# Decoder layer pipeline: new step order within a turn, the key/value weighting made its own step, the x2 split moved to GPSIMD

A Trainium2 kernel in raw Bass, reviewed for correctness before it was run.

## The reference

~~~python
import numpy as np
import jax
import jax.numpy as jnp
def _softmax(x, axis=-1):
    return jax.nn.softmax(x, axis=axis)
def _gelu(x):
    return jax.nn.gelu(x, approximate=True)
def _silu(x):
    return jax.nn.silu(x)
def _sigmoid(x):
    return jax.nn.sigmoid(x)
def _layernorm(x, axis=-1, eps=1e-05):
    m = jnp.mean(x, axis=axis, keepdims=True)
    v = jnp.var(x, axis=axis, keepdims=True)
    return (x - m) / jnp.sqrt(v + eps)
def _scatter_add(tgt, idx, src, axis=0):
    return tgt.at[idx].add(src)
def _segment_sum(src, seg, n):
    return jax.ops.segment_sum(src, seg, n)
kernel_name = 'mk_decoder_postln_d1_seqx_r8_25d5a0'
def setup_inputs(seed: int=0):
    np.random.seed(seed)
    _w = jnp.asarray
    def _rec_inputs():
        import jax
        import jax.numpy as jnp
        _rk = jax.random.key(seed)
        x = 7.22e-05 + 1 * jax.random.normal(jax.random.fold_in(_rk, 1), (32, 128, 128), jnp.float32)
        _lenS = 128 - jax.random.randint(jax.random.fold_in(_rk, 7), (32,), 0, max(1, 128 // 4) + 1, jnp.int32)
        _lenS2 = 128 - jax.random.randint(jax.random.fold_in(_rk, 8), (32,), 0, max(1, 128 // 4) + 1, jnp.int32)
        _ctx_1024P = jax.random.normal(jax.random.fold_in(_rk, 11), (32, 16, 128), jnp.float32)
        _ctx_1024c = jax.random.dirichlet(jax.random.fold_in(_rk, 511), 0.3 * jnp.ones((16,), jnp.float32), (32, 128))
        _ctx_1024t = jnp.einsum('bsk,bkd->bsd', _ctx_1024c, _ctx_1024P)
        _ctx_1024t = _ctx_1024t * jax.lax.rsqrt(jnp.mean(jnp.square(_ctx_1024t)) + 1e-12) * 0.953939
        ctx_1024 = 4.13588e-05 + 0.999923 * (_ctx_1024t + 0.3 * jax.random.normal(jax.random.fold_in(_rk, 611), (32, 128, 128), jnp.float32))
        return (x, ctx_1024)
    x, ctx_1024 = _rec_inputs()
    def _L0_attn_setup():
        import jax, jax.numpy as jnp
        import numpy as np
        NUM_LANDMARKS = 64
        key = jax.random.key(seed)
        ks = jax.random.split(key, 4)
        B, S, D = (4, 512, 128)
        init = 0.02
        return {'hidden_states': jax.random.normal(ks[0], (B, S, D), dtype=jnp.float32), 'Wq': jax.random.normal(ks[1], (D, D), dtype=jnp.float32) * init, 'bq': jnp.zeros((D,), dtype=jnp.float32), 'Wk': jax.random.normal(ks[2], (D, D), dtype=jnp.float32) * init, 'bk': jnp.zeros((D,), dtype=jnp.float32), 'Wv': jax.random.normal(ks[3], (D, D), dtype=jnp.float32) * init, 'bv': jnp.zeros((D,), dtype=jnp.float32)}
    _L0_attn_all = _L0_attn_setup()
    _L0_attn_in = {k: v for k, v in _L0_attn_all.items() if k in ('Wq', 'bq', 'Wk', 'bk', 'Wv', 'bv')}
    del _L0_attn_all
    def _L0_xattn_setup():
        import jax, jax.numpy as jnp
        import numpy as np
        D_MODEL = 128
        N_HEADS = 16
        HEAD_DIM = D_MODEL // N_HEADS
        key = jax.random.key(seed)
        ks = jax.random.split(key, 6)
        B, S = (4, 256)
        query = jax.random.normal(ks[0], (B, S, D_MODEL), dtype=jnp.float32)
        key_value = jax.random.normal(ks[1], (B, S, D_MODEL), dtype=jnp.float32)
        scale = 1.0 / np.sqrt(D_MODEL)
        Wq = jax.random.normal(ks[2], (D_MODEL, D_MODEL), dtype=jnp.float32) * scale
        Wk = jax.random.normal(ks[3], (D_MODEL, D_MODEL), dtype=jnp.float32) * scale
        Wv = jax.random.normal(ks[4], (D_MODEL, D_MODEL), dtype=jnp.float32) * scale
        Wo = jax.random.normal(ks[5], (D_MODEL, D_MODEL), dtype=jnp.float32) * scale
        return {'query': query, 'key_value': key_value, 'Wq': Wq, 'Wk': Wk, 'Wv': Wv, 'Wo': Wo}
    _L0_xattn_all = _L0_xattn_setup()
    _L0_xattn_in = {k: v for k, v in _L0_xattn_all.items() if k in ('Wq', 'Wk', 'Wv', 'Wo')}
    del _L0_xattn_all
    def _L0_ffn_setup():
        import jax, jax.numpy as jnp
        import numpy as np
        B, S, D, H, O, E, K = (4, 256, 128, 256, 128, 8, 2)
        key = jax.random.key(seed)
        ks = jax.random.split(key, 8)
        x = jax.random.normal(ks[0], (B, S, D), dtype=jnp.float32)
        gate_w = jax.random.uniform(ks[1], (E, D), dtype=jnp.float32, minval=-1, maxval=1) * np.sqrt(6.0 / D)
        gate_b = jnp.zeros((E,), dtype=jnp.float32)
        w1 = jax.random.uniform(ks[2], (E, D, H), dtype=jnp.float32, minval=-1, maxval=1) * np.sqrt(6.0 / D)
        b1 = jnp.zeros((E, H), dtype=jnp.float32)
        w2 = jax.random.uniform(ks[3], (E, H, O), dtype=jnp.float32, minval=-1, maxval=1) * np.sqrt(6.0 / H)
        b2 = jnp.zeros((E, O), dtype=jnp.float32)
        return {'x': x, 'gate_w': gate_w, 'gate_b': gate_b, 'w1': w1, 'b1': b1, 'w2': w2, 'b2': b2}
    _L0_ffn_all = _L0_ffn_setup()
    _L0_ffn_in = {k: v for k, v in _L0_ffn_all.items() if k in ('gate_w', 'gate_b', 'w1', 'b1', 'w2', 'b2')}
    del _L0_ffn_all
    return {'x': x, 'ctx_1024': ctx_1024, 'L0_attn_Wq': _L0_attn_in['Wq'], 'L0_attn_bq': _L0_attn_in['bq'], 'L0_attn_Wk': _L0_attn_in['Wk'], 'L0_attn_bk': _L0_attn_in['bk'], 'L0_attn_Wv': _L0_attn_in['Wv'], 'L0_attn_bv': _L0_attn_in['bv'], 'L0_xattn_Wq': _L0_xattn_in['Wq'], 'L0_xattn_Wk': _L0_xattn_in['Wk'], 'L0_xattn_Wv': _L0_xattn_in['Wv'], 'L0_xattn_Wo': _L0_xattn_in['Wo'], 'L0_ffn_gate_w': _L0_ffn_in['gate_w'], 'L0_ffn_gate_b': _L0_ffn_in['gate_b'], 'L0_ffn_w1': _L0_ffn_in['w1'], 'L0_ffn_b1': _L0_ffn_in['b1'], 'L0_ffn_w2': _L0_ffn_in['w2'], 'L0_ffn_b2': _L0_ffn_in['b2']}
def reference(x, ctx_1024, L0_attn_Wq, L0_attn_bq, L0_attn_Wk, L0_attn_bk, L0_attn_Wv, L0_attn_bv, L0_xattn_Wq, L0_xattn_Wk, L0_xattn_Wv, L0_xattn_Wo, L0_ffn_gate_w, L0_ffn_gate_b, L0_ffn_w1, L0_ffn_b1, L0_ffn_w2, L0_ffn_b2):
    import jax
    import jax.numpy as jnp
    def _L0_attn_ref(hidden_states, Wq, bq, Wk, bk, Wv, bv):
        import jax, jax.numpy as jnp
        import numpy as np
        NUM_LANDMARKS = 64
        B, S, D = hidden_states.shape
        L = NUM_LANDMARKS
        q = hidden_states @ Wq + bq
        k = hidden_states @ Wk + bk
        v = hidden_states @ Wv + bv
        q = jax.nn.softmax(q, axis=-1)
        k = jax.nn.softmax(k, axis=-1)
        k_landmarks = k.reshape(B, L, S // L, D).mean(axis=2)
        kernel_1 = jnp.einsum('bqd,bkd->bqk', q, k_landmarks)
        kernel_2 = jnp.einsum('bkd,bld->bkl', k_landmarks, k)
        kernel_3 = k * v
        mid = jnp.einsum('bkl,bld->bkd', kernel_2, kernel_3)
        output = jnp.einsum('bqk,bkd->bqd', kernel_1, mid)
        return output
    def _L0_xattn_ref(query, key_value, Wq, Wk, Wv, Wo):
        import jax, jax.numpy as jnp
        import numpy as np
        D_MODEL = 128
        N_HEADS = 16
        HEAD_DIM = D_MODEL // N_HEADS
        B, S, _ = query.shape
        H, Dh = (N_HEADS, HEAD_DIM)
        q = (query @ Wq.T).reshape(B, S, H, Dh).transpose(0, 2, 1, 3)
        k = (key_value @ Wk.T).reshape(B, S, H, Dh).transpose(0, 2, 1, 3)
        v = (key_value @ Wv.T).reshape(B, S, H, Dh).transpose(0, 2, 1, 3)
        scale = Dh ** (-0.5)
        scores = jnp.einsum('bhqd,bhkd->bhqk', q, k) * scale
        causal = jnp.tril(jnp.ones((S, S), dtype=bool))
        scores = jnp.where(causal, scores, -jnp.inf)
        attn = jax.nn.softmax(scores, axis=-1)
        out = jnp.einsum('bhqk,bhkd->bhqd', attn, v)
        out = out.transpose(0, 2, 1, 3).reshape(B, S, H * Dh)
        return out @ Wo.T
    def _L0_ffn_ref(x, gate_w, gate_b, w1, b1, w2, b2):
        import jax, jax.numpy as jnp
        import numpy as np
        B, S, D, H, O, E, K = (4, 256, 128, 256, 128, 8, 2)
        logits = jnp.einsum('bsd,ed->bse', x, gate_w) + gate_b
        probs = jax.nn.softmax(logits, axis=-1)
        topk_vals, topk_idx = jax.lax.top_k(probs, K)
        h = jax.nn.relu(jnp.einsum('bsd,edh->bseh', x, w1) + b1)
        expert_out = jnp.einsum('bseh,eho->bseo', h, w2) + b2
        sel = jnp.take_along_axis(expert_out, topk_idx[..., None], axis=2)
        return jnp.sum(sel * topk_vals[..., None], axis=2)
    x = _layernorm(x + _L0_attn_ref(x, L0_attn_Wq, L0_attn_bq, L0_attn_Wk, L0_attn_bk, L0_attn_Wv, L0_attn_bv), axis=-1)
    x = _layernorm(x + _L0_xattn_ref(x, ctx_1024, L0_xattn_Wq, L0_xattn_Wk, L0_xattn_Wv, L0_xattn_Wo), axis=-1)
    x = _layernorm(x + _L0_ffn_ref(x, L0_ffn_gate_w, L0_ffn_gate_b, L0_ffn_w1, L0_ffn_b1, L0_ffn_w2, L0_ffn_b2), axis=-1)
    return x
_drawn_inputs = setup_inputs
def setup_inputs(seed=0):
    import zlib
    import numpy as np
    out = dict(_drawn_inputs(seed))
    spreads = {'L0_attn_bq': (0.0, 2.0),
     'L0_attn_bk': (0.0, 2.0),
     'L0_attn_bv': (0.0, 0.8),
     'L0_ffn_gate_b': (0.0, 0.1),
     'L0_ffn_b1': (0.0, 0.1),
     'L0_ffn_b2': (0.0, 0.1)}
    factors = {'L0_attn_Wq': 25.324, 'L0_attn_Wk': 8.0, 'L0_attn_Wv': 8.0}
    for name, (base, spread) in spreads.items():
        noise = np.random.default_rng([zlib.crc32(name.encode()), seed]).standard_normal(out[name].shape)
        drawn = base * np.exp(spread * noise) if base else spread * noise
        out[name] = jnp.asarray(drawn.astype(out[name].dtype))
    for name, factor in factors.items():
        out[name] = (out[name] * factor).astype(out[name].dtype)
    return out
~~~

## The kernel before

This version passed the check below.

Parts that the change does not touch are left out, as marked.

~~~python
import concourse.bass as bass
from concourse import mybir
from contextlib import ExitStack
F32 = mybir.dt.float32
BF16 = mybir.dt.bfloat16
F32R = mybir.dt.float32r
ALU = mybir.AluOpType
ACT = mybir.ActivationFunctionType
AX = mybir.AxisListType.X
P = 128
EPS = 1e-5
MASKED = -1e30
LOWEST = -3e38
def decoder_layer(nc, x, x_t, ctx_t, w_qkv, b_qkv, xwq_t, xwk_t, xwv_t, xwo_t, gate_t, gate_b, w1, b1, w2, b2, out):
    NB, S, D = x.shape
    E, _, HID = w1.shape
    GB = 2
    T = GB * S
    NG = NB // GB
    NH, DH = 16, 8
    NJ = NH // 2
    QUADS = NH // 4
    UNITS = GB * QUADS
    LAG = 2
    SCALE = float(DH) ** -0.5
    NHB = HID // P
    K_OUT = 32
    Q_PART = [0, 0, 0, 1, 1, 2]
    K_PART = [0, 1, 2, 0, 1, 0]
    TERMS = len(Q_PART)
    PAIR = 2 * DH
    M_ROW = TERMS * PAIR
    NMR = NJ * GB
    N_FILLS = 9
    HALVED = 6
    OUTS = E + GB - 1
    OUT_BY = [e + (GB - 1) * (e > HALVED) for e in range(E)]
    assert D == P and S == P and NHB == 2 and M_ROW + 6 <= P
    with ExitStack() as ctx:
        def sb(name, shape, dt=F32):
            return ctx.enter_context(nc.sbuf_tensor(name, shape, dt))
        def sem(name):
            return ctx.enter_context(nc.semaphore(name))
# ... lines 44 to 102 left out
        x2 = sb("x2", [P, GB, D])
        x2T = sb("x2T", [P, T])
        x2_hi = sb("x2_hi", [P, T], F32R)
        x2_lo = sb("x2_lo", [P, T], F32R)
        lg = sb("lg", [P, GB, 2 * E])
        top = sb("top", [P, GB, 8])
# ... lines 109 to 117 left out
        gT = sb("gT", [P, GB, S])
        hs = sb("hs", [P, 2, NHB, T])
        acc = sb("acc", [P, 2, GB, D])
        o_s = sb("o_s", [P, GB, D])
        stats = [sb(f"stats{n}", [P, GB, 6]) for n in range(3)]
        mv = [sb(f"mv{n}", [P, GB, 2]) for n in range(3)]
        veps = [sb(f"veps{n}", [P, GB]) for n in range(3)]
        rstd = [sb(f"rstd{n}", [P, GB]) for n in range(3)]
        W = [ctx.enter_context(nc.psum_tensor(f"W{n}", [P, 512], F32)) for n in range(5)]
        HB = [ctx.enter_context(nc.psum_tensor(f"HB{n}", [P, 512], F32)) for n in range(2)]
        YB = ctx.enter_context(nc.psum_tensor("YB", [P, 512], F32))
        const_step, dve_set, consts_ready = sem("const_step"), sem("dve_set"), sem("consts_ready")
        bias_in, bias_step, bias_ready = sem("bias_in"), sem("bias_step"), sem("bias_ready")
        attn_w_in, xattn_w_in, expert_w_in = sem("attn_w_in"), sem("xattn_w_in"), sem("expert_w_in")
        w1_hi_done, w1_lo_done = sem("w1_hi_done"), sem("w1_lo_done")
        x_in, xT_in, cT_in, q_in, k_in, m_in = (sem(n) for n in ("x_in", "xT_in", "cT_in", "q_in", "k_in", "m_in"))
        gateb_in_stores = sem("gateb_in_stores")
        qkv_ps, mk_ps, eqT_ps, gh_ps, r_ps, attn_ps = (sem(n) for n in ("qkv_ps", "mk_ps", "eqT_ps", "gh_ps", "r_ps", "attn_ps"))
        x1T_ps, kq_ps, v_ps = (sem(n) for n in ("x1T_ps", "kq_ps", "v_ps"))
        s_ps, mT_ps, st_ps, av_ps, oo_ps, onT_ps, y_ps = (sem(n) for n in ("s_ps", "mT_ps", "st_ps", "av_ps", "oo_ps", "onT_ps", "y_ps"))
        x2T_ps, lg_ps, gT_ps, b2_ps, h_ps, ye_ps = (sem(n) for n in ("x2T_ps", "lg_ps", "gT_ps", "b2_ps", "h_ps", "ye_ps"))
        e_done, mk_done, eqT_done, r_done, x1T_done = (sem(n) for n in ("e_done", "mk_done", "eqT_done", "r_done", "x1T_done"))
        p1_done, p2_done, exp_done, oT_done, onT_done, mT_done = (sem(n) for n in ("p1_done", "p2_done", "exp_done", "oT_done", "onT_done", "mT_done"))
        x2T_done, x2_hi_done, eg_done, gT_done, h_done = (sem(n) for n in ("x2T_done", "x2_hi_done", "eg_done", "gT_done", "h_done"))
        nmax_done, rs1_done, kn_done, kv_done, gh_done, r1_done, x1_done = (
            sem(n) for n in ("nmax_done", "rs1_done", "kn_done", "kv_done", "gh_done", "r1_done", "x1_done"))
        vaug_done, rest_done, p3_done, q_zb_done, nm_done, nm_step = (
            sem(n) for n in ("vaug_done", "rest_done", "p3_done", "q_zb_done", "nm_done", "nm_step"))
        rden_done, on_done, r2_done, x2_done, x2_lo_done = (sem(n) for n in ("rden_done", "on_done", "r2_done", "x2_done", "x2_lo_done"))
        lg_done, top_step, sum_step, gates_done, bias_done = (sem(n) for n in ("lg_done", "top_step", "sum_step", "gates_done", "bias_done"))
        acc_done, o_done = sem("acc_done"), sem("o_done")
        stats_done = [sem(f"stats{n}_done") for n in range(3)]
        mv_done = [sem(f"mv{n}_done") for n in range(3)]
        sel_done = sem("sel_done")
        veps_done = [sem(f"veps{n}_done") for n in range(3)]
        rstd_done = [sem(f"rstd{n}_done") for n in range(3)]
        def wait(eng, s, value):
            if not (isinstance(value, int) and value <= 0):
                eng.wait_ge(s, value)
        def hold(eng, s, value):
            at_least = value if isinstance(value, int) else eng.snap(eng.to_reg(value))
            eng.wait_ge(consts_ready, 1)
            eng.wait_ge(s, at_least)
        def waits(eng, *pairs):
            known = [(s, v if isinstance(v, int) else eng.snap(eng.to_reg(v))) for s, v in pairs]
            for s, v in known:
                wait(eng, s, v)
        def turn(t, par, do):
            def run(step, back, *more):
                if not isinstance(t, int) or 0 <= t - back < NG:
                    do(step, t - back, (par + back) % 2, *more)
            run("project", 0)
            run("score_maxima", 1, 0)
            run("score_maxima", 1, 1)
            run("transpose_x2", 2)
            run("feature_maxima", 0)
            run("score_maxima", 1, 2)
            run("split_x2", 2)
            run("load_next", -1)
            run("score_maxima", 1, 3)
            run("gate_logits", 2)
            run("score_maxima", 1, 4)
            run("hidden", 2, 0)
            run("top_two", 2)
            run("score_maxima", 1, 5)
            run("hidden", 2, 1)
            run("normalise_k", 0)
            run("weigh", 2)
            run("keep_k", 0)
            run("score_maxima", 1, 6)
            run("gates", 2)
            run("expert_out", 2, 0)
            run("gather", 2, 0)
            run("score_maxima", 1, 7)
            run("project_k", 0)
            run("hidden", 2, 2)
            run("split_maxima", 1)
            run("expert_out", 2, 1)
            run("transpose_gates", 2)
            run("landmarks", 0)
            run("send_maxima", 1)
            run("gather", 2, 1)
            run("gate_bias", 2)
            run("first_part", 0, 0)
            run("key_products", 0)
            run("add_bias", 2)
            run("moments_out", 3)
            run("hidden", 2, 3)
            run("combine_products", 0)
            run("other_parts", 0, 0)
            run("norm_out", 3)
            run("expert_out", 2, 2)
            run("gather", 2, 2)
            run("self_output", 0)
            run("load_next_x", -1)
            run("attend", 1, 0)
            run("attend", 1, 1)
            run("deviation_x1", 0)
            run("hidden", 2, 4)
            run("norm_x1", 0)
            run("attend", 1, 2)
            run("expert_out", 2, 3)
            run("gather", 2, 3)
            run("attend", 1, 3)
            run("transpose_x1", 0)
            run("hidden", 2, 5)
            run("attend", 1, 4)
            run("project_q", 0)
            run("expert_out", 2, 4)
            run("first_part", 0, 1)
            run("gather", 2, 4)
            run("attend", 1, 5)
            run("collect", 1, 0)
            run("other_parts", 0, 1)
            run("hidden", 2, 6)
            run("attend", 1, 6)
            run("normalise", 1, 0)
            run("expert_out", 2, 5)
            run("gather", 2, 5)
            run("attend", 1, 7)
            run("transpose_on", 1, 0)
            run("attend", 1, 8)
            run("project_v", 0)
            run("cross_output", 1, 0)
            run("attend", 1, 9)
            run("collect", 1, 1)
            run("spread_q", 0, 0)
            run("hidden", 2, 7)
            run("normalise", 1, 1)
            run("keep_v", 0)
            run("expert_out", 2, 6, 0)
            run("store", 3)
            run("transpose_on", 1, 1)
            run("gather", 2, 6, 0)
            run("expert_out", 2, 6, 1)
            run("gather", 2, 6, 1)
            run("cross_output", 1, 1)
            run("expert_out", 2, 7)
            run("moments_x2", 1)
            run("spread_q", 0, 1)
            run("gather", 2, 7)
            run("norm_x2", 1)
        LOOP = (3, NG - 1)
        def pipeline(eng, do):
            for t in range(LOOP[0]):
                turn(t, t % 2, do)
            with eng.Fori(LOOP[0], LOOP[1] - 1, 2) as t:
                turn(t, LOOP[0] % 2, do)
                turn(t + 1, (LOOP[0] + 1) % 2, do)
            for t in range(LOOP[1], NG + 3):
                turn(t, t % 2, do)
        assert (LOOP[1] - LOOP[0]) % 2 == 0
        block = ctx.enter_context(nc.Block())
        @block.sync
        def _(sp):
            def load_tokens_t(g):
                wait(sp, qkv_ps, g * GB)
                sp.dma_start(xT_s[:, :], x_t[:, bass.ds(g * T, T)]).then_inc(xT_in, 16)
            def load_tokens(g):
                wait(sp, r1_done, g * GB)
                sp.dma_start(x_s[:, :, :], x[bass.ds(g * GB, GB), :, :].rearrange("b s d -> s b d")).then_inc(x_in, 16)
            def load_context(g):
                waits(sp, (v_ps, g), (kq_ps, 2 * g))
                sp.dma_start(cT_s[:, :], ctx_t[:, bass.ds(g * T, T)]).then_inc(cT_in, 16)
            def do(step, g, par, *more):
                if step == "send_maxima":
                    sp.wait_ge(mT_done, g + 1)
                    for n in range(2):
                        sp.dma_start(q_zb[M_ROW + 3 * n:M_ROW + 3 * n + 3, n, :, :, :].rearrange("p j b s -> p (j b s)"),
                                     mT[3 * NMR * n:3 * NMR * (n + 1), :]).then_inc(m_in, 16)
                elif step == "load_next" and not (isinstance(g, int) and g == 0):
                    load_tokens_t(g)
                elif step == "load_next_x" and not (isinstance(g, int) and g == 0):
                    load_tokens(g)
                elif step == "other_parts":
                    q = more[0]
                    if q:
                        waits(sp, (q_zb_done, 2 * g), (p1_done, 2 * g + 2))
                    else:
                        waits(sp, (st_ps, UNITS * (g - 1)), (p1_done, 2 * g + 1))
                    for part, done in ((0, None), (1, p2_done), (2, p3_done)):
                        if done:
                            sp.wait_ge(done, 2 * g + 1 + q)
                        for n in range(TERMS):
                            rows = slice(PAIR * n, PAIR * n + PAIR)
                            if (Q_PART if q else K_PART)[n] == part:
                                dst = q_dn[rows, :, :, :] if q else k_dn[rows, par, :, :, :]
                                sp.dma_start(dst.rearrange("d j b s -> d j (b s)"), parts[:, q, part, :]).then_inc(q_in if q else k_in, 16)
                elif step == "project_v" and not (isinstance(g, int) and g == NG - 1):
                    load_context(g + 1)
            sp.dma_start(wqkv_s[:, :].rearrange("p (w n) -> p w n", w=3), w_qkv.rearrange("w p n -> p w n")).then_inc(attn_w_in, 16)
            load_tokens_t(0)
            load_tokens(0)
# ... lines 311 to 315 left out
            sp.wait_ge(dve_set, 3)
            sp.dma_start(gate_s[:, 0:E], gate_t).then_inc(expert_w_in, 16)
            sp.dma_start(b2_s[0:E, :], b2).then_inc(expert_w_in, 16)
            sp.dma_start(b1_s[:, :, :], b1).then_inc(expert_w_in, 16)
            sp.dma_start(w1_s[:, :, :], w1.rearrange("e d h -> d e h")).then_inc(expert_w_in, 16)
            sp.dma_start(w2_s[:, :, :, :], w2.rearrange("e (n p) o -> p e n o", p=P)).then_inc(expert_w_in, 16)
            sp.wait_ge(consts_ready, 1)
            pipeline(sp, do)
        @block.gpsimd
        def _(pool):
            pool.dma_start(bias_bc[:, :], b_qkv.rearrange("(o n) -> o n", o=1).broadcast_to([P, 3 * D])).then_inc(bias_in, 16)
            pool.dma_start(gateb_s[:, :], gate_b.rearrange("(o n) -> o n", o=1).broadcast_to([P, E])).then_inc(gateb_in_stores, 16)
            for tile, value in ((ident, 0.0), (ident_b, 0.0), (pairs, 0.25), (mask4, 0.0), (m_tmp, 1.0), (par_tmp, 1.0),
                                (eps_s, EPS), (mhalf, -0.5)):
                pool.memset(tile[tuple(slice(None) for _ in tile.shape)], value).then_inc(const_step, 1)
            pool.wait_ge(const_step, 8)
            for m in (ident, ident_b):
                pool.affine_select(out=m[:, :], in_=m[:, :], compare_op=ALU.not_equal, fill=1.0, base=0,
                                   pattern=[[-1, P]], channel_multiplier=1).then_inc(const_step, 1)
            pv = pairs[:, :].rearrange("p (j w) -> p j w", w=2)
            pool.affine_select(out=pv, in_=pv, compare_op=ALU.is_ge, fill=0.0, base=0,
                               pattern=[[-2, P // 2], [0, 2]], channel_multiplier=1).then_inc(const_step, 1)
            pool.affine_select(out=mask4[:, :, :], in_=mask4[:, :, :], compare_op=ALU.is_ge, fill=MASKED, base=0,
                               pattern=[[0, 4], [-1, S]], channel_multiplier=1).then_inc(const_step, 1)
            pool.affine_select(out=m_tmp[:, :], in_=m_tmp[:, :], compare_op=ALU.is_ge, fill=0.0,
                               base=-M_ROW, pattern=[[0, 1]], channel_multiplier=1).then_inc(const_step, 1)
            pool.affine_select(out=par_tmp[:, :], in_=par_tmp[:, :], compare_op=ALU.is_ge, fill=0.0,
                               base=0, pattern=[[-PAIR, P // PAIR]], channel_multiplier=1).then_inc(const_step, 1)
            pool.wait_ge(const_step, 14)
            pool.affine_select(out=pv, in_=pv, compare_op=ALU.is_ge, fill=0.0, base=1,
                               pattern=[[2, P // 2], [0, 2]], channel_multiplier=-1).then_inc(const_step, 1)
            pool.affine_select(out=m_tmp[:, :], in_=m_tmp[:, :], compare_op=ALU.is_ge, fill=0.0,
                               base=M_ROW + 5, pattern=[[0, 1]], channel_multiplier=-1).then_inc(const_step, 1)
            pool.affine_select(out=par_tmp[:, :], in_=par_tmp[:, :], compare_op=ALU.is_ge, fill=0.0,
                               base=DH - 1, pattern=[[PAIR, P // PAIR]], channel_multiplier=-1).then_inc(const_step, 1)
            def inverse_deviation(g, n):
                pool.wait_ge(mv_done[n], g + 1)
                pool.tensor_tensor(veps[n][:, :], mv[n][:, :, 1], eps_s[:, :], ALU.add).then_inc(veps_done[n], 1)
                pool.wait_ge(veps_done[n], g + 1)
                pool.tensor_tensor(rstd[n][:, :], veps[n][:, :], mhalf[:, :], ALU.pow).then_inc(rstd_done[n], 1)
            def do(step, g, par, *more):
                if step == "deviation_x1":
                    inverse_deviation(g, 0)
                elif step == "attend":
                    for u in [more[0] - 1] if 1 <= more[0] <= UNITS else []:
                        hold(pool, exp_done, UNITS * g + u + 1)
                        pool.affine_select(out=at[:, u % 3, :, :], in_=at[:, u % 3, :, :], compare_op=ALU.is_ge, fill=0.0,
                                           base=0, pattern=[[0, 4], [1, S]], channel_multiplier=-1).then_inc(sel_done, 1)
                elif step == "moments_x2":
                    inverse_deviation(g, 1)
                elif step == "moments_out":
                    inverse_deviation(g, 2)
                elif step == "store":
                    hold(pool, o_done, GB * (g + 1))
                    pool.dma_start(out[bass.ds(g * GB, GB), :, :].rearrange("b s d -> s b d"), o_s[:, :, :]).then_inc(gateb_in_stores, 16)
            pipeline(pool, do)
            pool.wait_ge(gateb_in_stores, 16 * (NG + 1))
        @block.scalar
        def _(act):
            def do(step, g, par, *more):
                if step == "hidden":
                    e = more[0]
                    act.wait_ge(h_ps, E * g + e + 1)
                    for n in range(NHB):
                        act.activation(hs[:, e % 2, n, :], HB[e % 2][:, n * T:n * T + T], ACT.Relu, bias=b1_s[:, e, n:n + 1]).then_inc(h_done, 1)
                elif step == "feature_maxima":
                    for b in range(GB):
                        act.wait_ge(nmax_done, GB * g + b + 1)
                        if b == 0:
                            wait(act, eqT_ps, g)
                            wait(act, kv_done, GB * g)
                            wait(act, x1_done, GB * g)
                        for n in range(2):
                            act.activation(eqk[:, b, n, :], W[4 - b][:, n * D:n * D + D], ACT.Exp, bias=nmax1[:, b, n:n + 1],
                                           accum_out=sum1[:, b, n:n + 1]).then_inc(e_done, 1)
                elif step == "transpose_gates":
                    act.wait_ge(gT_ps, g + 1)
                    act.activation(gT[:, :, :], W[2][:, 0:T].rearrange("p (b s) -> p b s", b=GB), ACT.Copy).then_inc(gT_done, 1)
                elif step == "weigh":
                    act.wait_ge(top_step, 7 * g + 6)
                    act.activation(eg[:, :, :], lsh[:, :, :], ACT.Exp).then_inc(eg_done, 1)
                elif step == "keep_k":
                    for b in range(GB):
                        act.wait_ge(rs1_done, GB * g + b + 1)
                        act.activation(kn[:, b, :], eqk[:, b, 1, :], ACT.Copy, scale=rs1[:, b, 1:2]).then_inc(kn_done, 1)
                elif step == "landmarks":
                    act.wait_ge(eqT_ps, g + 1)
                    act.activation(eqT[:, :], W[0][:, 0:T], ACT.Copy).then_inc(eqT_done, 1)
                    act.wait_ge(mk_ps, g + 1)
                    act.activation(mkkv[:, :, 0, :], W[1][:, 0:T].rearrange("p (b d) -> p b d", b=GB), ACT.Copy).then_inc(mk_done, 1)
                elif step == "send_maxima":
                    act.wait_ge(mT_ps, g + 1)
                    act.activation(mT[:, :], W[3][0:2 * 3 * NMR, 0:S // 2].bitcast(BF16), ACT.Copy).then_inc(mT_done, 1)
                elif step == "key_products":
                    act.wait_ge(gh_ps, g + 1)
                    act.activation(gh[:, :, :, :], W[0][:, :].rearrange("p (b n d) -> p b n d", b=GB, n=2), ACT.Copy).then_inc(gh_done, 1)
                elif step == "combine_products":
                    act.wait_ge(r_ps, g + 1)
                    act.activation(r_s[:, :, :], W[1][:, 0:T].rearrange("p (b d) -> p b d", b=GB), ACT.Copy).then_inc(r_done, 1)
                elif step == "transpose_x1":
                    act.wait_ge(x1T_ps, g + 1)
                    act.activation(x1T[:, :], W[4][:, 0:T], ACT.Copy).then_inc(x1T_done, 1)
                elif step == "first_part":
                    q = more[0]
                    act.wait_ge(kq_ps, 2 * g + 1 + q)
# ... lines 421 to 444 left out
                elif step == "transpose_x2":
                    act.wait_ge(x2T_ps, g + 1)
                    act.activation(x2T[:, :], W[2][:, 0:T], ACT.Copy).then_inc(x2T_done, 1)
                    act.activation(x2_hi[:, :], W[2][:, 0:T], ACT.Copy).then_inc(x2_hi_done, 1)
            act.wait_ge(consts_ready, 1)
            act.wait_ge(expert_w_in, 16 * 5)
# ... lines 451 to 453 left out
        def _(pe):
            mm = nc.tensor.matmul
            def do(step, g, par, *more):
                first = isinstance(g, int) and g == 0
                if step == "gate_logits":
                    pe.wait_ge(x2T_done, g + 1)
                    wait(pe, acc_done, GB * E * g)
                    for b in range(GB):
                        last = mm(YB[:, b * P:b * P + P], x2T[:, b * S:b * S + S], gate_s[:, :], start=True, stop=True)
                    last.then_inc(lg_ps, 1)
                elif step == "hidden":
                    e = more[0]
                    if e == 0:
                        pe.wait_ge(x2_hi_done, g + 1)
                        pe.wait_ge(x2_lo_done, g + 1)
                    if e >= 2:
                        pe.wait_ge(h_done, NHB * (E * g + e - 1))
                    for n in range(NHB):
                        block_n = slice(n * P, n * P + P)
                        for w, v in ((w1_lo, x2_hi), (w1_hi, x2_lo), (w1_hi, x2_hi)):
                            last = mm(HB[e % 2][:, n * T:n * T + T], w[:, e, block_n], v[:, :], start=(w is w1_lo), stop=(w is w1_hi and v is x2_hi))
                    last.then_inc(h_ps, 1)
                elif step == "expert_out":
                    e = more[0]
                    pe.wait_ge(h_done, NHB * (E * g + e + 1))
# ... lines 479 to 555 left out
                elif step == "self_output":
# ... lines 557 to 560 left out
                    last.then_inc(attn_ps, 1)
                elif step == "project_k":
                    pe.wait_ge(cT_in, 16 * (g + 1))
                    pe.wait_ge(kv_done, GB * (g + 1))
# ... lines 565 to 567 left out
                elif step == "transpose_x1":
# ... lines 569 to 572 left out
                    last.then_inc(x1T_ps, 1)
                elif step == "project_q":
                    pe.wait_ge(x1T_done, g + 1)
                    mm(W[4][:, T:2 * T], xwq_s[:, :], x1T[:, :], start=True, stop=True).then_inc(kq_ps, 1)
# ... lines 577 to 634 left out
        def _(dve):
# ... lines 636 to 648 left out
            dve.wait_ge(bias_step, 1)
            dve.tensor_tensor(bias_r[:, :], bias_bc[:, :], bias_p[:, 0, :], ALU.subtract).then_inc(bias_step, 1)
            dve.wait_ge(bias_step, 2)
            dve.tensor_copy(bias_p[:, 1, :], bias_r[:, :]).then_inc(bias_step, 1)
            dve.wait_ge(bias_step, 3)
            dve.tensor_tensor(bias_p[:, 2, :], bias_r[:, :], bias_p[:, 1, :], ALU.subtract).then_inc(bias_step, 1)
            dve.tensor_scalar(bias_t[:, 0, :], bias_p[:, 0, :], ident[:, 0:1], None, ALU.mult).then_inc(bias_step, 1)
            dve.wait_ge(bias_step, 5)
# ... lines 657 to 667 left out
            def norm(g, n, src, dst, done):
                dve.wait_ge(rstd_done[n], g + 1)
                for b in range(GB):
                    dve.tensor_scalar(dst[:, b, :], src[:, b, :], mv[n][:, b, 0:1], rstd[n][:, b:b + 1], ALU.subtract, ALU.mult).then_inc(done, 1)
            def do(step, g, par, *more):
                if step == "gate_logits":
# ... lines 674 to 680 left out
                    dve.tensor_copy(two[:, :, 0:2], top[:, :, 0:2]).then_inc(top_step, 1)
                    dve.tensor_tensor(lsh[:, :, :], lg[:, :, 0:E], top[:, :, 0:1].broadcast_to([P, GB, E]), ALU.subtract).then_inc(top_step, 1)
                elif step == "top_two":
                    hold(dve, top_step, 7 * g + 4)
# ... lines 685 to 698 left out
                elif step == "add_bias":
                    dve.wait_ge(b2_ps, g + 1)
                    dve.wait_ge(acc_done, GB * (E * g + 2))
                    dve.tensor_tensor(acc[:, par, :, :], W[2][:, T:2 * T].rearrange("p (b d) -> p b d", b=GB), acc[:, par, :, :], ALU.add).then_inc(bias_done, 1)
                elif step == "gather":
                    e = more[0]
                    dve.wait_ge(ye_ps, OUTS * g + OUT_BY[e] + (more[1] if more[1:] else 0) + 1)
# ... lines 706 to 711 left out
                            dve.wait_ge(acc_done, GB * (E * g + e - 1) + b + 1)
                        dve.scalar_tensor_tensor(acc[:, par, b, :], YB[:, b * D:b * D + D], gates[:, b, e:e + 1], (acc[:, par, b, :] if e else x2[:, b, :]),
                                                 ALU.mult, ALU.add).then_inc(acc_done, 1)
                elif step == "norm_x1":
                    norm(g, 0, r1, x1[:, par, :, :], x1_done)
                elif step == "moments_x2":
                    dve.wait_ge(r2_done, GB * (g + 1))
                    moments(g, 1, r2)
                elif step == "norm_x2":
                    norm(g, 1, r2, x2, x2_done)
                    if isinstance(g, int) and g == 0:
                        dve.wait_ge(w1_hi_done, 1)
                        dve.tensor_tensor(w1_lo[:, :, :], w1_s[:, :, :], w1_hi[:, :, :].bitcast(F32), ALU.subtract).then_inc(w1_lo_done, 1)
                elif step == "moments_out":
                    dve.wait_ge(acc_done, GB * E * (g + 1))
                    moments(g, 2, acc[:, par, :, :])
                elif step == "norm_out":
                    dve.wait_ge(gateb_in_stores, 16 * (g + 1))
                    norm(g, 2, acc[:, par, :, :], o_s, o_done)
                elif step == "feature_maxima":
                    for b in range(GB):
                        dve.wait_ge(qkv_ps, GB * g + b + 1)
                        wait(dve, e_done, 2 * GB * g)
                        dve.tensor_reduce(nmax1[:, b, :], W[4 - b][:, 0:2 * D].rearrange("p (n d) -> p n d", n=2), AX, ALU.max,
                                          negate=True).then_inc(nmax_done, 1)
                elif step == "spread_q":
                    dve.wait_ge(q_in, 16 * TERMS * (g + 1))
                    wait(dve, st_ps, UNITS * g)
                    for n in more:
                        dve.tensor_scalar(q_zb[:, n, :, :, :], q_dn[:, :, :, :], parity[:, n:n + 1], None, ALU.mult).then_inc(q_zb_done, 1)
                elif step == "score_maxima":
                    for u in more:
                        b, quad = u // QUADS, u % QUADS
                        dve.wait_ge(s_ps, UNITS * g + u + 1)
                        dve.tensor_reduce(nm[:, :, 2 * quad:2 * quad + 2, b], W[u % 2][:, :].rearrange("p (j r s) -> p r j s", j=2, r=2), AX,
                                          ALU.max, negate=True).then_inc(nm_done, 1)
                elif step == "split_maxima":
                    dve.wait_ge(nm_done, UNITS * (g + 1))
                    wait(dve, mT_ps, g)
                    src = nm[:, :, :, :].rearrange("p n j b -> p n (j b)")
                    res = nm_r[:, :, :, :].rearrange("p n j b -> p n (j b)")
                    dve.tensor_copy(nm_p[:, :, 0, :], src).then_inc(nm_step, 1)
                    dve.wait_ge(nm_step, 4 * g + 1)
                    dve.tensor_tensor(res, src, nm_p[:, :, 0, :], ALU.subtract).then_inc(nm_step, 1)
                    dve.wait_ge(nm_step, 4 * g + 2)
                    dve.tensor_copy(nm_p[:, :, 1, :], res).then_inc(nm_step, 1)
                    dve.wait_ge(nm_step, 4 * g + 3)
                    dve.tensor_tensor(nm_p[:, :, 2, :], res, nm_p[:, :, 1, :], ALU.subtract).then_inc(nm_step, 1)
                elif step == "normalise_k":
                    for b in range(GB):
                        dve.wait_ge(e_done, 2 * GB * g + 2 * b + 2)
                        dve.reciprocal(rs1[:, b, :], sum1[:, b, :]).then_inc(rs1_done, 1)
                    for b in range(GB):
                        dve.wait_ge(rs1_done, GB * g + b + 1)
                        dve.scalar_tensor_tensor(mkkv[:, b, 1, :], eqk[:, b, 1, :], rs1[:, b, 1:2], W[4 - b][:, 2 * D:3 * D],
                                                 ALU.mult, ALU.mult).then_inc(kv_done, 1)
                elif step == "self_output":
                    dve.wait_ge(x_in, 16 * (g + 1))
                    dve.wait_ge(attn_ps, g + 1)
                    for b in range(GB):
                        dve.scalar_tensor_tensor(r1[:, b, :], W[2][:, b * D:b * D + D], rs1[:, b, 0:1], x_s[:, b, :],
                                                 ALU.mult, ALU.add).then_inc(r1_done, 1)
                    dve.wait_ge(r1_done, GB * (g + 1))
                    moments(g, 0, r1)
                elif step == "first_part":
                    q = more[0]
                    dve.wait_ge(p1_done, 2 * g + 1 + q)
                    dve.tensor_tensor(rest[:, q, :], W[4][:, T * q:T * q + T], parts[:, q, 0, :], ALU.subtract).then_inc(rest_done, 1)
                elif step == "other_parts":
                    q = more[0]
                    dve.wait_ge(p2_done, 2 * g + 1 + q)
                    dve.tensor_tensor(parts[:, q, 2, :], rest[:, q, :], parts[:, q, 1, :], ALU.subtract).then_inc(p3_done, 1)
                elif step == "normalise":
                    for b in more:
                        dve.wait_ge(oo_ps, GB * g + b + 1)
                        heads = W[2 + b][:, :].rearrange("p (h k) -> p h k", k=K_OUT)
                        dve.reciprocal(rden[:, b, :], heads[:, :, DH]).then_inc(rden_done, 1)
                        dve.wait_ge(rden_done, GB * g + b + 1)
                        dve.tensor_tensor(on[:, b, :].rearrange("p (h d) -> p h d", h=NH), heads[:, :, 0:DH],
                                          rden[:, b, :].unsqueeze(2).broadcast_to([P, NH, DH]), ALU.mult).then_inc(on_done, 1)
                elif step == "cross_output":
                    for b in more:
                        dve.wait_ge(y_ps, GB * g + b + 1)
                        dve.tensor_tensor(r2[:, b, :], W[2 + b][:, D:2 * D], x1[:, par, b, :], ALU.add).then_inc(r2_done, 1)
                elif step == "split_x2":
                    dve.wait_ge(x2T_done, g + 1)
                    dve.wait_ge(x2_hi_done, g + 1)
                    dve.tensor_tensor(x2_lo[:, :], x2T[:, :], x2_hi[:, :].bitcast(F32), ALU.subtract).then_inc(x2_lo_done, 1)
            dve.wait_ge(gateb_in_stores, 16)
            pipeline(dve, do)
_ORDER = ["x", "x_t", "ctx_t", "w_qkv", "b_qkv", "xwq_t", "xwk_t", "xwv_t", "xwo_t", "gate_t", "gate_b", "w1", "b1", "w2", "b2"]
def kernel(**inputs):
    import numpy as _np
    import concourse.bacc as _bacc
    from concourse import mybir as _mybir
    from concourse.bass_utils import run_bass_kernel_spmd as _run
    a = {k: _np.asarray(v) for k, v in inputs.items()}
    nb, s, d = a["x"].shape
    e, hid = a["L0_ffn_b1"].shape
    def by_parity(w):
        return w.T.reshape(d, 8, 2, 8).transpose(0, 2, 3, 1).reshape(d, d)
    laid = {
        "x": a["x"],
        "x_t": a["x"].reshape(nb * s, d).T,
        "ctx_t": a["ctx_1024"].reshape(nb * s, d).T,
        "w_qkv": _np.stack([a["L0_attn_Wq"], a["L0_attn_Wk"], a["L0_attn_Wv"]]),
        "b_qkv": _np.concatenate([a["L0_attn_bq"], a["L0_attn_bk"], a["L0_attn_bv"]]),
        "xwq_t": by_parity(a["L0_xattn_Wq"]),
        "xwk_t": by_parity(a["L0_xattn_Wk"]),
        "xwv_t": a["L0_xattn_Wv"].T,
        "xwo_t": a["L0_xattn_Wo"].T,
        "gate_t": a["L0_ffn_gate_w"].T,
        "gate_b": a["L0_ffn_gate_b"],
        "w1": a["L0_ffn_w1"],
        "b1": a["L0_ffn_b1"].reshape(e, hid // 128, 128).transpose(2, 0, 1),
        "w2": a["L0_ffn_w2"],
        "b2": a["L0_ffn_b2"],
    }
    nc = _bacc.Bacc("TRN2", target_bir_lowering=False, num_devices=1)
    arrays, args = {}, []
    for name in _ORDER:
        v = _np.ascontiguousarray(laid[name])
        arrays[f"in_{name}"] = v
        args.append(nc.dram_tensor(f"in_{name}", v.shape, _mybir.dt.from_np(v.dtype), kind="ExternalInput").ap())
    args.append(nc.dram_tensor("out_0", a["x"].shape, _mybir.dt.float32, kind="ExternalOutput").ap())
    decoder_layer(nc, *args)
    r = _run(nc, [arrays], core_ids=[0])
    return r.results[0]["out_0"]
~~~

## The change

The change shortens each pipeline turn by spreading the expert, attention and norm steps more evenly over the engines. The last expert's output and gather slide into the next turn. The k·v weighting becomes a separate step, `weigh_values`, placed after `landmarks` so that the reciprocals are long finished by then, and `project_k` follows later. The `x2_lo` subtraction moves from the Vector engine to GPSIMD, which has spare time there.

~~~diff
--- before.py
+++ after.py
@@ -166,9 +166,11 @@
             def run(step, back, *more):
                 if not isinstance(t, int) or 0 <= t - back < NG:
                     do(step, t - back, (par + back) % 2, *more)
             run("project", 0)
+            run("expert_out", 3, 7)
             run("score_maxima", 1, 0)
+            run("gather", 3, 7)
             run("score_maxima", 1, 1)
             run("transpose_x2", 2)
             run("feature_maxima", 0)
             run("score_maxima", 1, 2)
@@ -188,75 +190,74 @@
             run("gates", 2)
             run("expert_out", 2, 0)
             run("gather", 2, 0)
             run("score_maxima", 1, 7)
-            run("project_k", 0)
             run("hidden", 2, 2)
             run("split_maxima", 1)
-            run("expert_out", 2, 1)
             run("transpose_gates", 2)
             run("landmarks", 0)
+            run("weigh_values", 0)
+            run("expert_out", 2, 1)
             run("send_maxima", 1)
             run("gather", 2, 1)
             run("gate_bias", 2)
-            run("first_part", 0, 0)
+            run("project_k", 0)
             run("key_products", 0)
             run("add_bias", 2)
-            run("moments_out", 3)
+            run("first_part", 0, 0)
             run("hidden", 2, 3)
             run("combine_products", 0)
             run("other_parts", 0, 0)
-            run("norm_out", 3)
+            run("moments_out", 3)
             run("expert_out", 2, 2)
             run("gather", 2, 2)
+            run("norm_out", 3)
             run("self_output", 0)
             run("load_next_x", -1)
             run("attend", 1, 0)
+            run("hidden", 2, 4)
             run("attend", 1, 1)
             run("deviation_x1", 0)
-            run("hidden", 2, 4)
+            run("expert_out", 2, 3)
             run("norm_x1", 0)
+            run("gather", 2, 3)
             run("attend", 1, 2)
-            run("expert_out", 2, 3)
-            run("gather", 2, 3)
+            run("hidden", 2, 5)
             run("attend", 1, 3)
             run("transpose_x1", 0)
-            run("hidden", 2, 5)
+            run("expert_out", 2, 4)
+            run("gather", 2, 4)
+            run("project_q", 0)
+            run("first_part", 0, 1)
             run("attend", 1, 4)
-            run("project_q", 0)
-            run("expert_out", 2, 4)
-            run("first_part", 0, 1)
-            run("gather", 2, 4)
+            run("hidden", 2, 6)
             run("attend", 1, 5)
             run("collect", 1, 0)
             run("other_parts", 0, 1)
-            run("hidden", 2, 6)
+            run("expert_out", 2, 5)
+            run("gather", 2, 5)
             run("attend", 1, 6)
             run("normalise", 1, 0)
-            run("expert_out", 2, 5)
-            run("gather", 2, 5)
             run("attend", 1, 7)
             run("transpose_on", 1, 0)
             run("attend", 1, 8)
             run("project_v", 0)
             run("cross_output", 1, 0)
             run("attend", 1, 9)
             run("collect", 1, 1)
+            run("expert_out", 2, 6, 0)
+            run("gather", 2, 6, 0)
             run("spread_q", 0, 0)
-            run("hidden", 2, 7)
             run("normalise", 1, 1)
             run("keep_v", 0)
-            run("expert_out", 2, 6, 0)
+            run("expert_out", 2, 6, 1)
             run("store", 3)
             run("transpose_on", 1, 1)
-            run("gather", 2, 6, 0)
-            run("expert_out", 2, 6, 1)
             run("gather", 2, 6, 1)
+            run("hidden", 2, 7)
             run("cross_output", 1, 1)
-            run("expert_out", 2, 7)
             run("moments_x2", 1)
             run("spread_q", 0, 1)
-            run("gather", 2, 7)
             run("norm_x2", 1)
         LOOP = (3, NG - 1)
         def pipeline(eng, do):
             for t in range(LOOP[0]):
@@ -364,8 +365,12 @@
                 elif step == "moments_x2":
                     inverse_deviation(g, 1)
                 elif step == "moments_out":
                     inverse_deviation(g, 2)
+                elif step == "split_x2":
+                    pool.wait_ge(x2T_done, g + 1)
+                    pool.wait_ge(x2_hi_done, g + 1)
+                    pool.tensor_tensor(x2_lo[:, :], x2T[:, :], x2_hi[:, :].bitcast(F32), ALU.subtract).then_inc(x2_lo_done, 1)
                 elif step == "store":
                     hold(pool, o_done, GB * (g + 1))
                     pool.dma_start(out[bass.ds(g * GB, GB), :, :].rearrange("b s d -> s b d"), o_s[:, :, :]).then_inc(gateb_in_stores, 16)
             pipeline(pool, do)
@@ -760,10 +765,10 @@
                 elif step == "normalise_k":
                     for b in range(GB):
                         dve.wait_ge(e_done, 2 * GB * g + 2 * b + 2)
                         dve.reciprocal(rs1[:, b, :], sum1[:, b, :]).then_inc(rs1_done, 1)
-                    for b in range(GB):
-                        dve.wait_ge(rs1_done, GB * g + b + 1)
+                elif step == "weigh_values":
+                    for b in range(GB):
                         dve.scalar_tensor_tensor(mkkv[:, b, 1, :], eqk[:, b, 1, :], rs1[:, b, 1:2], W[4 - b][:, 2 * D:3 * D],
                                                  ALU.mult, ALU.mult).then_inc(kv_done, 1)
                 elif step == "self_output":
                     dve.wait_ge(x_in, 16 * (g + 1))
@@ -792,12 +797,8 @@
                 elif step == "cross_output":
                     for b in more:
                         dve.wait_ge(y_ps, GB * g + b + 1)
                         dve.tensor_tensor(r2[:, b, :], W[2 + b][:, D:2 * D], x1[:, par, b, :], ALU.add).then_inc(r2_done, 1)
-                elif step == "split_x2":
-                    dve.wait_ge(x2T_done, g + 1)
-                    dve.wait_ge(x2_hi_done, g + 1)
-                    dve.tensor_tensor(x2_lo[:, :], x2T[:, :], x2_hi[:, :].bitcast(F32), ALU.subtract).then_inc(x2_lo_done, 1)
             dve.wait_ge(gateb_in_stores, 16)
             pipeline(dve, do)
 _ORDER = ["x", "x_t", "ctx_t", "w_qkv", "b_qkv", "xwq_t", "xwk_t", "xwv_t", "xwo_t", "gate_t", "gate_b", "w1", "b1", "w2", "b2"]
 def kernel(**inputs):
~~~

## The check

The check is the build for the chip, then a run in the instruction-level simulator with its race detector on. The run must end, and the outputs must be finite and agree with the reference within bounds. The ways it can end:

A. it passes
B. a data race: two accesses to the same memory (SBUF, PSUM or DRAM) that nothing orders, a PSUM bank conflict among them
C. a semaphore race: a wait that different increments can meet, or an increment or clear that is not ordered with a wait and can change what the wait sees
D. deadlock or hang: instructions wait on each other for ever, whether the build finds the cycle, the simulator stops, or the run times out
E. NaN or inf turns up in an output or on the way
F. wrong values: finite, but they differ from the reference by more than the check allows
G. a read of memory that was never written or still holds another tile's data, or an access out of bounds
H. the build refuses the kernel: no space, an operand or instruction that the hardware rules do not allow, or a check of the builder such as low-precision accumulation
I. the chip stops the program with an error

## The review, before the run

**Expert 7 slid into the next turn.** `run("expert_out", 3, 7)` and `run("gather", 3, 7)` run while 0 <= t-3 < NG, and turns go to NG+2, so all NG groups are covered.
- `acc` parity is (t+3)%2, the group's own parity.
- `gate_logits` writes YB behind `wait(pe, acc_done, GB * E * g)`, which the earlier gather(3,7) satisfies.
- `gates` is rewritten later on Vector, behind its wait for `sum_step`, which `weigh` raises after gather(3,7).
- HB[1] and hs[:,1] are reused by hidden(2,1), after expert_out(3,7) on PE. Safe.

**hs and HB inside a turn.** On PE, expert_out e-2 still precedes hidden e for every e from 2 to 7; for example expert_out 5 precedes hidden 7. `pe.wait_ge(h_done, NHB * (E * g + e - 1))` still protects HB. Safe.

**x2_lo on GPSIMD.** It waits for `x2T_done` and `x2_hi_done`, and PE waits for `x2_lo_done`. Earlier PE reads of `x2_lo` finish before `x2T_ps`, which leads to the ACT copies GPSIMD waits for. All operands are in SBUF. The subtraction is unchanged. Safe.

**moments_out, norm_out, store.** gather(3,7) precedes moments_out. GPSIMD meets moments_out before deviation_x1, as Vector does. The store count 16*(g+1) is unchanged. Safe.

**project_k, first_part, project_q.** `project_k` still waits for `kv_done` before writing W[4], and its consumers wait for `kq_ps`. Every visible wait is met by a step earlier in the common order, or by work of the same step that does not wait for it, so no cycle appears.

**rs1 in weigh_values.** This deserves the least trust. `normalise_k` writes `rs1[:, b, :]` with a Vector reciprocal. `weigh_values` reads `rs1[:, b, 1:2]` as a per-partition scalar on the same engine. The old line `dve.wait_ge(rs1_done, GB * g + b + 1)` is gone and the new step has no wait.

The Trainium skill's "VectorE: DVE Perf Modes" page says program order and the drain do not make a same-engine read-after-write safe. The rest of this kernel follows that rule: `rden_done`, `nm_step`, `acc_done` and `veps_done` are all waited for by the engine that raised them.

From turn 1 on, steps of older groups stand between the two. `split_maxima` waits for `nm_done` at UNITS*(g+1). The last such increment comes from score_maxima(1,7), a Vector instruction after the reciprocals, so the order is covered indirectly.

Turn 0 has none of this. `score_maxima` and `split_maxima` have back 1, `gates` and `gather` back 2 or 3, and `run` skips them all at t = 0. The visible Vector sequence is: wait e_done 2, reciprocal 0, wait e_done 4, reciprocal 1, weighting 0, weighting 1. Both e_done waits concern ACT work that precedes the reciprocals. ACT's `keep_k` waits for `rs1_done`, but nothing returns from it to Vector before the weighting. The reads of `rs1` for b = 0 and 1 are therefore unordered with their writes. One Vector instruction lies between each pair, so values would probably be right, but a detector that orders by semaphores should report it.

**W[3] in weigh_values against send_maxima.** The second weighting reads `W[3][:, 2 * D:3 * D]`, while the transposed maxima go into W[3] columns 0 to 63. Before, PE passed `pe.wait_ge(kv_done, GB * (g + 1))` in `project_k` ahead of send_maxima. Now project_k comes after it. Of Vector's work, expert_out(2,1) waits only for gather(2,0), which precedes the weighting on Vector. Unless the PE code not shown for the maxima transposes waits for `kv_done`, PE can write this bank while Vector reads it, from turn 1 on. The columns are disjoint, but the skill's "PSUM — Partial Sum Buffer" page counts that as a bank collision. This cannot be closed from the lines shown; the turn 0 gap comes earlier in any case.

**Numerics and shapes.** No formula, dtype or index changed; `weigh_values` uses the same operands. NaN, wrong values or a build refusal seem unlikely.

Chances: A 0.18, B 0.73, C 0.01, D 0.03, E 0.01, F 0.02, G 0.01, H 0.01, I 0.00.

Forecast: B

## The result

The version failed with a data race.

~~~text
RaceCondition: Single-core race (core 0)
READ(rs1) without proper synchronization with prior op WRITE(rs1) which is DVE instruction #23, but this READ is only synchronized with DVE instructions through #22.
Prior Instruction I-3357 : DVE Reciprocal wait:S[e_done]>=2 out=[dt.float32@rs1_set:[[4, 128], [1, 2]]] in=[dt.float32@sum1_set:[[4, 128], [1, 2]]]  update:S[rs1_done]++1
Current Instruction I-3360 : DVE TensorScalarPtr out=[dt.float32@mkkv_set+128:[[512, 128], [1, 128]]] in=[dt.float32@eqk_set+128:[[512, 128], [1, 128]], dt.float32@rs1_set+1:[[4, 128], [1, 1]], dt.float32@W4_set+256:[[512, 128], [1, 128]]] op0=AluOpType.mult reverse0=False op1=AluOpType.mult reverse1=False apply_transpose=False is_tensor_scalar_addr=False is_scalar_tensor_tensor=True is_tensor_tensor_scan=False negate_second_output=False  update:S[kv_done]++1
~~~

## The repair

A later version passed the same check. Against the failing version:

~~~diff
--- before.py
+++ after.py
@@ -762,18 +762,19 @@
                     dve.tensor_copy(nm_p[:, :, 1, :], res).then_inc(nm_step, 1)
                     dve.wait_ge(nm_step, 4 * g + 3)
                     dve.tensor_tensor(nm_p[:, :, 2, :], res, nm_p[:, :, 1, :], ALU.subtract).then_inc(nm_step, 1)
                 elif step == "normalise_k":
                     for b in range(GB):
                         dve.wait_ge(e_done, 2 * GB * g + 2 * b + 2)
                         dve.reciprocal(rs1[:, b, :], sum1[:, b, :]).then_inc(rs1_done, 1)
                 elif step == "weigh_values":
                     for b in range(GB):
+                        dve.wait_ge(rs1_done, GB * g + b + 1)
                         dve.scalar_tensor_tensor(mkkv[:, b, 1, :], eqk[:, b, 1, :], rs1[:, b, 1:2], W[4 - b][:, 2 * D:3 * D],
                                                  ALU.mult, ALU.mult).then_inc(kv_done, 1)
                 elif step == "self_output":
                     dve.wait_ge(x_in, 16 * (g + 1))
                     dve.wait_ge(attn_ps, g + 1)
                     for b in range(GB):
                         dve.scalar_tensor_tensor(r1[:, b, :], W[2][:, b * D:b * D + D], rs1[:, b, 0:1], x_s[:, b, :],
                                                  ALU.mult, ALU.add).then_inc(r1_done, 1)
                     dve.wait_ge(r1_done, GB * (g + 1))
~~~

## Why

The fault is the wait that the change dropped while it split one step in two. Before the change, `normalise_k` ran both reciprocals and then, for each b, did `dve.wait_ge(rs1_done, GB * g + b + 1)` before the weighting. The new `weigh_values` keeps the `dve.scalar_tensor_tensor(mkkv[:, b, 1, :], eqk[:, b, 1, :], rs1[:, b, 1:2], ...` line and has no wait at all.

The operands in the message identify the place.
- The prior instruction waits for `S[e_done]>=2`. The code waits for 2·GB·g + 2·b + 2, which is 2 only for g = 0, b = 0.
- The current instruction writes `mkkv_set+128`, reads `rs1_set+1` and reads `W4_set+256`. Those are `mkkv[:, 0, 1, :]`, `rs1[:, 0, 1:2]` and `W[4]` from column 2·D = 256, so b = 0 again.
- The current instruction carries no wait, only `update:S[kv_done]++1`.

In turn 0 every step with back 1, 2 or 3 is skipped by `0 <= t - back < NG`. What is left on Vector around the fault is, in order:
1. wait `e_done` 2, reciprocal b = 0;
2. wait `e_done` 4, reciprocal b = 1;
3. weighting b = 0;
4. weighting b = 1.

The last wait before the weighting is for `e_done` 4. ACT raises it after its exponentials for b = 1, and those waited for `nmax_done` 2. The wait therefore proves that Vector has finished through the second `tensor_reduce` of `feature_maxima`, and nothing later. This fits the message: the reciprocal is DVE instruction #23 and the read is ordered only through #22. That #22 is that reduction is inferred from the visible steps; the message does not name it.

The weighting for b = 1 has the same gap in turn 0, but only one report is printed. In turns 1 to NG-1, `split_maxima` stands between the two steps and waits for `nm_done` at UNITS·(g+1). The last of those increments comes from `run("score_maxima", 1, 7)`, a Vector instruction that follows the reciprocals. So later turns are ordered by an unrelated step, and only turn 0 shows the hole.

The repair adds one line, `dve.wait_ge(rs1_done, GB * g + b + 1)`, inside the `weigh_values` loop. With GB = 2 and g = 0 it asks for 1 and then 2. Only the reciprocals are seen to raise `rs1_done`, in order, so each value names exactly the reciprocal that is needed. Both reciprocals stand earlier in the same queue, so the wait adds no cycle of waits. This is a cure: it orders the read after the completed write in every turn, without leaning on `split_maxima`.

The rest of the change stayed as it was and the repaired version passed. The later place of `project_k`, expert 7's move into the next turn, and `split_x2` on GPSIMD have nothing to do with the fault.

The repaired version also bears on the weighting's read of `W[3]` against the transposed maxima. The check raised no objection with that order unchanged and with no new ordering for PE. Which line, if any, orders the two is not visible, because the PE code for the maxima is among the lines left out.

No run shows whether any value came out wrong in the failing version.

## On a chip

The Trainium skill's "VectorE: DVE Perf Modes" page reports that, with no semaphore between two consecutive Vector operations, a per-partition scalar operand is read stale, and that one intervening Vector operation removes this. Here the other reciprocal, or the other weighting, lies between each write and its read, so by that measurement the values would probably be right on a chip. No chip run is shown, and the code guarantees nothing there.

## The review in hindsight

The review forecast B and named the pair of instructions that the tool reported. The deciding step was to ask what lies between `normalise_k` and `weigh_values` in turn 0, after seeing that the line with `rs1_done` was gone and not replaced. From turn 1 on, `split_maxima` hides the gap, so a reading of the steady state alone would have called the code safe. Checking that both `e_done` waits concern work ahead of the reciprocals, and that nothing returns from `keep_k` to Vector before the weighting, closed the other ways out.

It also separated the detector's view from the likely values, noting the one Vector instruction between each write and its read.

Its second suspicion, `W[3]` against the maxima, was left open with the reason stated. The repaired version passed with that order unchanged, so the check found no fault there. The lines needed to close it were not printed, and the review rightly gave it less weight than the turn 0 gap.

## What to carry to other kernels

When one step is cut in two and its halves are moved apart, list the waits of the old step and find each one in the new halves. On the Vector engine, distance in program order does not replace a wait, even between two of its own instructions. Trace the first turns of a software pipeline separately: steps of older groups that order things by accident in the steady state are skipped there.
